# A change to a kernel

A Trainium2 kernel in Tile for eight cores. Each change is traced through the code before it is run; then its result is given, and at the end why.

## The inputs

From the reference program:

~~~python
kernel_name = 'mk_prb_d1_jaxref_r4_fc8c6e'
_drawn_inputs = setup_float32
def setup_float32(seed: int=0):
    np.random.seed(seed)
    _w = jnp.asarray
    def _L0_attn_setup():
        import jax, jax.numpy as jnp
        import numpy as np
        H = 16
        D_IN = 512
        D_H = D_IN // H
        key = jax.random.key(0)
        k1, k2, k3 = jax.random.split(key, 3)
        b, L = (2, 512)
        x = jax.random.normal(k1, (b, L, D_IN), dtype=jnp.float32)
        W_qkv = jax.random.normal(k2, (3 * D_IN, D_IN), dtype=jnp.float32) * D_IN ** (-0.5)
        W_o = jax.random.normal(k3, (D_IN, D_IN), dtype=jnp.float32) * D_IN ** (-0.5)
        return {'x': x, 'W_qkv': W_qkv, 'W_o': W_o}
    _L0_attn_in = _L0_attn_setup()
    def _L0_ffn_setup():
        import jax, jax.numpy as jnp
        import numpy as np
        EPS = 1e-06
        Q_B = 128.0
        def layer_norm(x):
            mean = jnp.mean(x, axis=-1, keepdims=True)
            var = jnp.var(x, axis=-1, keepdims=True)
            return (x - mean) / jnp.sqrt(var + EPS)
        def absmax_quant(x):
            gamma = jnp.max(jnp.abs(x), axis=-1, keepdims=True)
            x_hat = jnp.clip(x * Q_B / gamma, -Q_B + EPS, Q_B - EPS)
            return x_hat * gamma / Q_B
        def ternarize_weights(w):
            gamma = jnp.mean(jnp.abs(w))
            return jnp.sign(jnp.round(w / (gamma + EPS))) * gamma
        def bitlinear(x, w):
            xn = layer_norm(x)
            x_hat = xn + jax.lax.stop_gradient(absmax_quant(xn) - xn)
            w_hat = w + jax.lax.stop_gradient(ternarize_weights(w) - w)
            return jnp.einsum('bsd,od->bso', x_hat, w_hat)
        key = jax.random.key(0)
        k1, k2, k3 = jax.random.split(key, 3)
        B, S, D = (4, 512, 512)
        x = jax.random.normal(k1, (B, S, D), dtype=jnp.float32)
        w_fc = jax.random.normal(k2, (4 * D, D), dtype=jnp.float32) / np.sqrt(D)
        w_proj = jax.random.normal(k3, (D, 4 * D), dtype=jnp.float32) / np.sqrt(4 * D)
        return {'x': x, 'w_fc': w_fc, 'w_proj': w_proj}
    _L0_ffn_in = _L0_ffn_setup()
    _d = {'L0_attn_x': _L0_attn_in['x'], 'L0_attn_W_qkv': _L0_attn_in['W_qkv'], 'L0_attn_W_o': _L0_attn_in['W_o'], 'L0_ffn_w_fc': _L0_ffn_in['w_fc'], 'L0_ffn_w_proj': _L0_ffn_in['w_proj']}
    _x0 = _d['L0_attn_x']
    _d['L0_attn_x'] = jax.random.normal(jax.random.fold_in(jax.random.key(0), 1), (8, 1024, 512), dtype=_x0.dtype)
    del _x0
    return _d
def setup_float32(seed=0):
    import zlib
    import numpy as np
    out = dict(_drawn_inputs(seed))
    spreads = {}
    factors = {}
    for name, (base, spread) in spreads.items():
        noise = np.random.default_rng([zlib.crc32(name.encode()), seed]).standard_normal(out[name].shape)
        drawn = base * np.exp(spread * noise) if base else spread * noise
        out[name] = jnp.asarray(drawn.astype(out[name].dtype))
    for name, factor in factors.items():
        out[name] = (out[name] * factor).astype(out[name].dtype)
    return out
def setup_inputs():
    return {k: jnp.asarray(v).astype(jnp.bfloat16) for k, v in setup_float32(0).items()}
~~~

## The kernel

This version passes the check below.

~~~python
from contextlib import ExitStack
from concourse import bass, mybir
from concourse.libnrt import get_dma_mask_from_physical
from concourse.masks import make_identity
from concourse.replica_groups import CoreAddress, logical_to_physical_core_id
F32, BF16 = mybir.dt.float32, mybir.dt.bfloat16
AF, ALU, AX = mybir.ActivationFunctionType, mybir.AluOpType, mybir.AxisListType
ET = mybir.EngineType
ALL8 = [list(range(8))]
CORES = ("core_a", "core_b", "hbm")
def input_shard_spec():
    return {
        "L0_attn_x": (CORES, None, None),
        "L0_ffn_w_fc": (CORES, None),
        "L0_ffn_w_proj": (None, CORES),
    }
def route(arm, src, dst):
    base = arm.logical - arm.logical % 8
    s = logical_to_physical_core_id(base + src, arm.node_id_4)
    d = logical_to_physical_core_id(base + dst, arm.node_id_4)
    a = CoreAddress.from_physical(d)
    return a.pnc, a.rid, get_dma_mask_from_physical(s, d)
def kernel(tc, ins, outs):
    nc = tc.nc
    x, wqkv, wo = ins["L0_attn_x"], ins["L0_attn_W_qkv"], ins["L0_attn_W_o"]
    wfc, wproj, out = ins["L0_ffn_w_fc"], ins["L0_ffn_w_proj"], outs[0]
    S32 = 32 ** -0.5
    with (
        ExitStack() as stack,
        tc.sbuf_pool(name="per", bufs=1) as per,
        tc.sbuf_pool(name="ov", bufs=1) as ov,
        tc.sbuf_pool(name="wk", bufs=2) as wk,
        tc.psum_pool(name="ps", bufs=3) as ps,
        tc.psum_pool(name="pm", bufs=1) as pm,
        tc.tile_pool(name="dr", bufs=1, space=bass.MemoryType.DRAM) as dr,
        tc.manual_schedule(engines={ET.PE, ET.Activation, ET.DVE, ET.Pool, ET.SP}),
    ):
        x_sb = per.tile([128, 2, 4, 512], BF16, name="x_sb")
        xnT = per.tile([128, 4, 1024], BF16, name="xnT")
        s2b = per.tile([128, 1024], F32, name="s2b")
        woT = per.tile([128, 4, 512], BF16, name="woT")
        wfcA = per.tile([128, 8, 1024], BF16, name="wfcA")
        wpA = per.tile([128, 8, 1024], BF16, name="wpA")
        KT = per.tile([128, 12 * 342], BF16, name="KT")
        V33 = per.tile([128, 32, 4, 33], BF16, name="V33")
        O = per.tile([128, 8, 512], BF16, name="O")
        ident = per.tile([128, 128], BF16, name="ident")
        ones_b = per.tile([128, 128], BF16, name="ones_b")
        ones_f = per.tile([128, 128], F32, name="ones_f")
        mv = per.tile([128, 8, 2], F32, name="mv")
        r1 = per.tile([128, 8], F32, name="r1")
        nmr1 = per.tile([128, 8], F32, name="nmr1")
        s2 = per.tile([128, 8], F32, name="s2")
        s2p = per.tile([128, 2, 8], BF16, name="s2p")
        tmp8 = per.tile([128, 8], F32, name="tmp8")
        part = per.tile([128, 2], F32, name="part")
        partA = per.tile([128, 8, 2], F32, name="partA")
        psm = per.tile([128, 2], F32, name="psm")
        ngam = per.tile([128, 2], F32, name="ngam")
        thr = per.tile([128, 2], F32, name="thr")
        nthr = per.tile([128, 2], F32, name="nthr")
        eps5 = per.tile([128, 1], F32, name="eps5")
        m2 = per.tile([128, 4, 2], F32, name="m2")
        bq = per.tile([128, 4], F32, name="bq")
        negC = per.tile([128, 4], F32, name="negC")
        blk = per.tile([128, 4], BF16, name="blk")
        eps6 = per.tile([128, 1], F32, name="eps6")
        Rb = per.tile([128, 512], F32, name="Rb")
        off = [0]
        def early(shape, name, at=None):
            n = 2
            for s in shape[1:]:
                n *= s
            if at is not None:
                return ov.tile(shape, BF16, name=name, offset=at)
            t = ov.tile(shape, BF16, name=name, offset=off[0])
            off[0] += (n + 31) // 32 * 32
            return t
        wraw = early([128, 12, 512], "wraw")
        wT = early([128, 4, 1536], "wT")
        woraw = early([128, 4, 512], "woraw")
        wfraw = early([128, 2, 512], "wfraw")
        wpraw = early([128, 4, 256], "wpraw")
        QN = early([128, 12 * 342], "QN")
        Vc = early([128, 32, 128], "Vc")
        sqs = early([128, 2, 1024], "sq")
        vsb2 = [early([114, 1536], f"vsb{i}") for i in range(2)]
        wfT = early([128, 4, 256], "wfT", 0)
        wpT = early([128, 2, 512], "wpT", 2048)
        wfq = early([128, 1024], "wfq", 4096)
        wpq = early([128, 1024], "wpq", 6144)
        dg = early([128, 2, 8, 128], "dg", 8192)
        xr = x[0].rearrange("(jh p a) d -> jh p a d", jh=2, a=4)
        wr = wqkv.rearrange("(et p) d -> p et d", p=128)
        nc.sync.dma_start(out=x_sb[:, 0, 0:2], in_=xr[0, :, 0:2])
        nc.scalar.dma_start(out=x_sb[:, 0, 2:4], in_=xr[0, :, 2:4])
        nc.sync.dma_start(out=wraw[:, 0:4], in_=wr[:, 0:4])
        nc.scalar.dma_start(out=wraw[:, 4:8], in_=wr[:, 4:8])
        nc.sync.dma_start(out=wraw[:, 8:12], in_=wr[:, 8:12])
        nc.sync.dma_start(out=x_sb[:, 1], in_=xr[1])
        nc.sync.dma_start(out=wfraw[:], in_=wfc.rearrange("(k p) d -> p k d", p=128))
        nc.sync.dma_start(out=wpraw[:], in_=wproj.rearrange("(k p) f -> p k f", p=128))
        nc.sync.dma_start(out=woraw[:], in_=wo.rearrange("(k p) d -> p k d", p=128))
        nc.scalar.preload_act_table_set("natural_log_exp_and_others")
        make_identity(nc, ident[:])
        nc.vector.memset(ones_b[:], 1.0)
        nc.vector.memset(ones_f[:], 1.0)
        nc.vector.memset(eps5[:], 1e-5)
        nc.vector.memset(blk[:], 0.0)
        for b in range(4):
            nc.vector.memset(blk[32 * b : 32 * b + 32, b : b + 1], 1.0)
        nc.vector.memset(eps6[:], 1e-6)
        nc.vector.memset(V33[:, :, :, 32:33], 1.0)
        early_ps = [True]
        mi_n, hold = [0], [None]
        def mi(shape, dt, name):
            if early_ps[0]:
                return ps.tile(shape, dt, name=name, tag="s")
            mi_n[0] += 1
            tag = {"ma": "mb", "mb": "ma"}[hold[0]] if hold[0] else ("ma", "mb")[mi_n[0] % 2]
            return pm.tile(shape, dt, name=name, tag=tag, bufs=1)
        def mm(o, l, r, st, sp):
            nc.tensor.matmul(o, lhsT=l, rhs=r, start=st, stop=sp)
        def copy(eng, o, i):
            if eng is nc.scalar:
                nc.scalar.activation(o, i, AF.Copy)
            else:
                eng.tensor_copy(o, i)
        xn_tiles = {}
        def ln_half(jh, eng):
            c = slice(4 * jh, 4 * jh + 4)
            for a in range(4):
                st = wk.tile([128, 6], F32, name="bst")
                nc.vector.bn_stats(st[:], x_sb[:, jh, a])
                nc.vector.bn_aggr(mv[:, 4 * jh + a], st[:])
            v = mv[:, c, 1]
            nc.scalar.activation(tmp8[:, c], v, AF.Ln, bias=eps5[:])
            nc.scalar.activation(r1[:, c], tmp8[:, c], AF.Exp, scale=-0.5)
            nc.vector.scalar_tensor_tensor(nmr1[:, c], mv[:, c, 0], -1.0, r1[:, c], ALU.mult, ALU.mult)
            for a in range(4):
                t = 4 * jh + a
                xn = wk.tile([128, 512], BF16, name="xn", bufs=4)
                eng.tensor_scalar(xn[:], x_sb[:, jh, a], r1[:, t : t + 1], nmr1[:, t : t + 1], ALU.mult, ALU.add)
                xn_tiles[jh, a] = xn
        def ln2():
            nc.vector.tensor_tensor(s2[:], r1[:], r1[:], ALU.mult)
            nc.vector.tensor_tensor(s2[:], s2[:], mv[:, :, 1], ALU.mult)
            nc.scalar.activation(s2[:], s2[:], AF.Ln, bias=eps6[:])
            nc.scalar.activation(s2[:], s2[:], AF.Exp, scale=-0.5)
            nc.vector.tensor_copy(s2p[:, 0], s2[:])
            nc.vector.tensor_tensor(s2p[:, 1], s2[:], s2p[:, 0], ALU.subtract)
            for i in range(2):
                for jh in range(2):
                    c = slice(4 * jh, 4 * jh + 4)
                    nc.gpsimd.tensor_tensor(dg[:, i, c], ident[:].unsqueeze(1).to_broadcast([128, 4, 128]),
                                            s2p[:, i, c].unsqueeze(2).to_broadcast([128, 4, 128]), ALU.mult)
        def s2bc(jh):
            p = mi([128, 4, 128], F32, "pmb")
            for i in range(2):
                mm(p[:], ones_b[:], dg[:, i, 4 * jh : 4 * jh + 4], i == 0, i == 1)
            nc.vector.tensor_copy(s2b[:].rearrange("q (jh p a) -> q jh a p", jh=2, a=4)[:, jh], p[:])
        def xT(jh, a0, dst, engs, pool=None):
            p = mi([128, 2, 4, 128], BF16, "pmt")
            for i in range(2):
                for dc in range(4):
                    nc.tensor.transpose(p[:, i, dc], xn_tiles[jh, a0 + i][:, dc * 128 : dc * 128 + 128], ident[:])
            d = dst[:].rearrange("q dc (jh p a) -> q jh a dc p", jh=2, a=4)
            for i in range(2):
                copy(engs[i], d[:, jh, a0 + i], p[:, i])
        def wtrans(et0, eng):
            p = mi([128, 2, 4, 128], BF16, "pmw")
            for i in range(2):
                for dc in range(4):
                    nc.tensor.transpose(p[:, i, dc], wraw[:, et0 + i, dc * 128 : dc * 128 + 128], ident[:])
            copy(eng, wT[:].rearrange("q dc (et e) -> q et dc e", e=128)[:, et0 : et0 + 2], p[:])
        bounds = [0, 86, 171, 257, 342]
        qk_eng = [0]
        def qkproj(ch, et0, engs):
            t0, t1 = bounds[ch], bounds[ch + 1]
            n = t1 - t0
            p = mi([128, 2, 2, 86], F32, "pmq")
            for qk in range(2):
                for e in range(2):
                    for dc in range(4):
                        b = 341 * qk
                        mm(p[:, qk, e, :n], wT[:, dc, (et0 + e) * 128 : (et0 + e) * 128 + 128],
                           xnT[:, dc, b + t0 : b + t1], dc == 0, dc == 3)
            for qk, dst in ((0, QN), (1, KT)):
                d = dst[:].rearrange("q (t e) -> q e t", e=12)[:, et0 : et0 + 2, t0:t1]
                copy(engs[qk], d, p[:, qk, :, :n])
        def norms(ch):
            sq = sqs
            nm = wk.tile([128, 2], F32, name="nm", bufs=1)
            dq = wk.tile([128, 2, 128], BF16, name="dq", bufs=1)
            def n1():
                q, k = QN[:, 1024 * ch : 1024 * ch + 1024], KT[:, 4 + 1024 * ch : 1028 + 1024 * ch]
                nc.vector.tensor_tensor(sq[:, 0], q, q, ALU.mult)
                nc.vector.tensor_tensor(sq[:, 1], k, k, ALU.mult)
            def n2():
                p = mi([128, 2, 8, 4], F32, "pmn")
                for i in range(2):
                    for t in range(8):
                        mm(p[:, i, t], sq[:, i, 128 * t : 128 * t + 128], blk[:], True, True)
                nc.vector.tensor_reduce(nm[:], p[:].rearrange("p i t b -> p i (t b)"), AX.X, ALU.max)
                for i in range(2):
                    nc.vector.tensor_scalar(dq[:, i], ident[:], nm[:, i : i + 1], None, ALU.mult)
            def n3():
                p = mi([128, 2, 128], F32, "pmd")
                mm(p[:], ones_b[:], dq[:], True, True)
                nc.vector.tensor_reduce(m2[:, ch], p[:], AX.X, ALU.max)
                e = bq[:, ch : ch + 1]
                nc.vector.tensor_scalar(e, m2[:, ch, 0:1], m2[:, ch, 1:2], 1e-30, ALU.mult, ALU.add)
                nc.scalar.activation(e, e, AF.Ln)
                nc.scalar.activation(e, e, AF.Exp, scale=0.5)
                nc.vector.tensor_scalar(e, e, -1.02 * S32, 70.0, ALU.mult, ALU.add)
                nc.vector.tensor_scalar(negC[:, ch : ch + 1], e, 0.0, None, ALU.min)
                ready.add(ch)
            return n1, n2, n3
        ready = set()
        qd = {}
        QR = {}
        def qstore(ch):
            t = dr.tile([128, 1024], BF16, name=f"qd{ch}")
            nc.sync.dma_start(out=t[:], in_=QN[:, 1024 * ch : 1024 * ch + 1024])
            qd[ch] = t
        def qload(ch, qc):
            t = per.tile([128, 2, 1024], BF16, name="QR", bufs=4)
            src = qd[ch][:].rearrange("(a d) j -> d a j", a=4)
            for rg in range(4):
                nc.sync.dma_start(out=t[32 * rg : 32 * rg + 32], in_=src[:, 2 * qc : 2 * qc + 2])
            QR[ch, qc] = t
        vd = dr.tile([342, 1536], BF16, name="vd")
        vsbs = {}
        def vproj(vt, ec, eng=None):
            if ec == 0:
                vsbs[vt] = vsb2[vt % 2]
            p = mi([114, 512], F32, "pmv")
            tk = 682 + 114 * vt
            for dc in range(4):
                mm(p[:], xnT[:, dc, tk : tk + 114], wT[:, dc, ec * 512 : ec * 512 + 512], dc == 0, dc == 3)
            copy(eng or nc.vector, vsbs[vt][:, ec * 512 : ec * 512 + 512], p[:])
            if ec == 2:
                nc.sync.dma_start(out=vd[114 * vt : 114 * vt + 114], in_=vsbs[vt][:])
                h0, h1 = ((0, 10), (10, 20), (20, 32))[vt]
                vf = vd[:].flatten()[1024 : 1024 + 16384 * 32].rearrange("(hh p e) -> p hh e", p=128, e=128)
                nc.sync.dma_start(out=Vc[:, h0:h1], in_=vf[:, h0:h1])
                nc.gpsimd.tensor_copy(V33[:, h0:h1, :, 0:32], Vc[:, h0:h1].rearrange("q h (b d) -> q h b d", b=4))
        Pt = {}
        def step(segs):
            P = per.tile([128, 4, 512], BF16, name="P", bufs=6)
            w = 512 // len(segs)
            h0 = segs[0][1]
            for pair in range(2):
                s = ps.tile([128, 2, 512], F32, name="s", tag="s")
                for n, (c, h, half) in enumerate(segs):
                    q = QR[h // 4, min(c, 1)]
                    jq = 256 * (h % 4) + (128 if c == 3 else 0)
                    j = 4 + 256 * h + 128 * half
                    for i in range(2):
                        b = 2 * pair + i
                        sl = slice(32 * b, 32 * b + 32)
                        rhs = q[sl, :, jq : jq + 256] if c == 0 else q[sl, (0, 0, 1, 1)[c], jq : jq + w]
                        mm(s[:, i, n * w : n * w + w], KT[sl, j : j + 128], rhs, True, True)
                nc.scalar.activation(P[:, 2 * pair : 2 * pair + 2], s[:], AF.Exp, scale=S32, bias=negC[:, h0 // 4 : h0 // 4 + 1])
            for n, (c, h, half) in enumerate(segs):
                Pt[c, h, half] = (P, n * w, w)
        tiles_of = {0: (0, 1, 2, 3), 1: (4, 5), 2: (6,), 3: (7,)}
        def pv(c, hs):
            ts = tiles_of[c]
            p = mi([128, 4, 33], F32, "pmo")
            n = 0
            for h in hs:
                for i in range(len(ts)):
                    for half in range(2):
                        P, o, w = Pt[c, h, half]
                        for b in range(4):
                            mm(p[:, n], P[:, b, o + 128 * i : o + 128 * i + 128], V33[:, 2 * h + half, b],
                               half == 0 and b == 0, half == 1 and b == 3)
                    n += 1
            rl = wk.tile([128, 4, 1], F32, name="rl")
            nc.vector.reciprocal(rl[:, :n], p[:, :n, 32:33])
            if len(hs) == 1:
                o, q, l = O[:, ts[0] : ts[0] + n, 32 * hs[0] : 32 * hs[0] + 32], p[:, :n, 0:32], rl[:, :n]
            else:
                o = O[:, ts[0], 32 * hs[0] : 32 * hs[0] + 32 * n].rearrange("q (h d) -> q h d", h=n)
                q, l = p[:, :n, 0:32], rl[:, :n]
            nc.vector.tensor_tensor(o, q, l.to_broadcast([128, n, 32]), ALU.mult)
        hT = None
        def ffn1(ft, t2):
            r, k = ft // 2, ft % 2
            p = mi([128, 512], F32, "pmf")
            for dc in range(4):
                mm(p[:], wfcA[:, r, dc * 256 + 128 * k : dc * 256 + 128 * k + 128], xnT[:, dc, 512 * t2 : 512 * t2 + 512], dc == 0, dc == 3)
            nc.vector.tensor_tensor(hT[:, t2, ft], p[:], s2b[:, 512 * t2 : 512 * t2 + 512], ALU.mult)
        AA, VV = (nc.scalar, nc.scalar), (nc.vector, nc.vector)
        ln_half(0, nc.vector)
        for i in range(4):
            wtrans(2 * i, nc.scalar)
        xT(0, 0, xnT, VV)
        xT(0, 2, xnT, VV)
        for i in range(4, 6):
            wtrans(2 * i, nc.scalar)
        for i in range(3):
            qkproj(0, 2 * i, AA)
        ln_half(1, nc.vector)
        for i in range(3, 6):
            qkproj(0, 2 * i, AA)
        qstore(0)
        qload(0, 0)
        n1, n2, n3 = norms(0)
        n1()
        for i in range(3):
            qkproj(1, 2 * i, AA)
        for i, raw in enumerate((wfraw, wpraw)):
            pos = wk.tile([128, 1024], BF16, name="pos", bufs=1)
            nc.scalar.activation(pos[:], raw[:].rearrange("q a b -> q (a b)"), AF.Abs, accum_out=part[:, i : i + 1])
        def g_exchange():
            with tc.collective(replica_groups=ALL8, shared_outs=[partA[:]], sems=1) as cc:
                (rv,) = cc.sems
                inc = cc.remote_dma_broadcast_einops(partA[:], part[:], remote_sem=rv, repeat="R p f -> S p R f")
                cc.wait_inc(rv, inc, acquire=[partA[:]])
        g_exchange()
        xT(1, 0, xnT, VV)
        n2()
        for i in range(3, 6):
            qkproj(1, 2 * i, AA)
        xT(1, 2, xnT, AA)
        n3()
        qstore(1)
        qload(1, 0)
        def fc_trans():
            p = mi([128, 4, 2, 128], BF16, "pmx")
            for k in range(2):
                for dc in range(4):
                    nc.tensor.transpose(p[:, dc, k], wfraw[:, k, dc * 128 : dc * 128 + 128], ident[:])
            nc.vector.tensor_copy(wfT[:].rearrange("q dc (k f) -> q dc k f", k=2), p[:])
            p = mi([128, 2, 4, 128], BF16, "pmy")
            for k in range(2):
                for oc in range(4):
                    nc.tensor.transpose(p[:, k, oc], wpraw[:, oc, k * 128 : k * 128 + 128], ident[:])
            nc.vector.tensor_copy(wpT[:].rearrange("q k (oc o) -> q k oc o", oc=4), p[:])
        fc_trans()
        for ec in range(3):
            vproj(0, ec, nc.scalar)
        def gamma():
            nc.vector.tensor_reduce(psm[:], partA[:].rearrange("p r f -> p f r"), AX.X, ALU.add)
            p = mi([128, 2], F32, "pmg")
            mm(p[:], ones_f[:], psm[:], True, True)
            nc.vector.tensor_scalar(ngam[:], p[:], -(2.0 ** -20), None, ALU.mult)
            nc.vector.tensor_scalar(thr[:], ngam[:], -0.5, 0.5e-6, ALU.mult, ALU.add)
            nc.vector.tensor_scalar(nthr[:], thr[:], -1.0, None, ALU.mult)
        def ternary(i):
            raw, q, dst = ((wfT, wfq, wfcA), (wpT, wpq, wpA))[i]
            flat = raw[:].rearrange("q a b -> q (a b)")
            pos = wk.tile([128, 1024], BF16, name="pos", bufs=1)
            nc.gpsimd.tensor_scalar(pos[:], flat, thr[:, i : i + 1], None, ALU.is_gt)
            nc.gpsimd.tensor_scalar(q[:], flat, nthr[:, i : i + 1], None, ALU.is_lt)
            nc.gpsimd.tensor_tensor(q[:], q[:], pos[:], ALU.subtract)
            with tc.collective(replica_groups=ALL8, shared_outs=[dst[:]], sems=1) as cc:
                (rv,) = cc.sems
                inc = cc.remote_dma_broadcast_einops(dst[:], q[:], remote_sem=rv, repeat="R p f -> S p R f")
                cc.wait_inc(rv, inc, acquire=[dst[:]])
        def wo_trans(k0):
            if True:
                p = mi([128, 2, 4, 128], BF16, "pmz")
                for i in range(2):
                    for dc in range(4):
                        nc.tensor.transpose(p[:, i, dc], woraw[:, k0 + i, dc * 128 : dc * 128 + 128], ident[:])
                nc.vector.tensor_copy(woT[:].rearrange("q dc (k e) -> q k dc e", k=4)[:, k0 : k0 + 2], p[:])
        early_ps[0] = False
        fills = []
        F = lambda c, f: fills.append((c, f))
        def norm_items(ch):
            n1, n2, n3 = norms(ch)
            return [(0, n1), (400, n2), (100, n3)]
        def mix(*cols):
            n = max(map(len, cols))
            for i in range(n):
                for c in cols:
                    if i < len(c):
                        F(*c[i])
        QI = lambda ch: [(750, lambda i=i: qkproj(ch, 2 * i, VV)) for i in range(6)]
        VI = lambda vt: [(1050, lambda ec=ec: vproj(vt, ec)) for ec in range(3)]
        SL = lambda ch: [(0, lambda: (qstore(ch), qload(ch, 0)))]
        mix(QI(2)[:5], norm_items(1))
        F(*QI(2)[5])
        F(100, gamma)
        F(0, lambda: ternary(0))
        F(0, lambda: (qstore(2), qload(2, 0)))
        mix(VI(1), [(0, lambda: ternary(1)), (0, ln2)])
        mix(QI(3), norm_items(2) + [(600, lambda: s2bc(0)), (600, lambda: s2bc(1))])
        F(0, lambda: (qstore(3), qload(3, 0)))
        mix(VI(2), norm_items(3), [(450, lambda: wo_trans(0)), (450, lambda: wo_trans(2))])
        def start_late():
            nonlocal hT
            hT = ov.tile([128, 2, 16, 512], BF16, name="hT", offset=0)
        F(0, start_late)
        F(0, lambda: late_tiles())
        F(0, lambda: rsum1())
        for t2 in range(2):
            for ft in range(16):
                F(1050, lambda ft=ft, t2=t2: ffn1(ft, t2))
        done = [0.0]
        def run_fill(target):
            while fills and done[0] < target:
                c, f = fills.pop(0)
                done[0] += c
                f()
        stepsA = [[(0, h, half)] for h in range(16) for half in range(2)]
        stepsB = [[(1, h, 0), (1, h, 1)] for h in range(16)]
        for c in (2, 3):
            stepsB += [[(c, h + i, half) for i in range(2) for half in range(2)] for h in range(0, 16, 2)]
        pend = []
        def after(segs):
            hs = [h for c, h, half in segs if half == 1]
            if hs:
                pend.append((segs[0][0], hs))
        gel = [False]
        def gelu():
            gel[0] = True
            for jh in range(2):
                for g in range(4):
                    v = hT[:, jh, 4 * g : 4 * g + 4]
                    nc.scalar.activation(v, v, AF.Gelu, scale=ngam[:, 0:1])
            nc.scalar.preload_act_table_set("natural_log_exp_and_others")
        st_sb = per.tile([128, 8, 2], F32, name="st_sb")
        sc = per.tile([128, 8], F32, name="sc")
        nmu = per.tile([128, 8], F32, name="nmu")
        def late_tiles():
            nonlocal t2b, h2s, hs2, ob
            t2b = ov.tile([128, 8, 512], BF16, name="t2b", offset=32768)
            hs2 = ov.tile([128, 8, 512], BF16, name="hs2", offset=40960)
            ob = [ov.tile([128, 512], BF16, name=f"ob{i}", offset=49152 + 1024 * i) for i in range(2)]
            h2s = ov.tile([128, 16, 512], BF16, name="h2", offset=51200)
        t2b = h2s = hs2 = ob = None
        def h_tok(ft, jh, a):
            return hT[:, jh, ft, a:512:4]
        def scratch(jh):
            if jh == 0:
                return h2s[:], hs2[:]
            return wfcA[:].rearrange("q r (k o) -> q (r k) o", k=2), xnT[:].rearrange("q d (k o) -> q (d k) o", k=2)
        def fold(jh, k):
            v = hT[:, jh]
            sq, sm = scratch(jh)
            A = nc.vector.tensor_tensor
            if k < 8:
                eng = nc.vector if k in (3, 7) else nc.gpsimd
                eng.tensor_tensor(sq[:, 2 * k : 2 * k + 2], v[:, 2 * k : 2 * k + 2], v[:, 2 * k : 2 * k + 2], ALU.mult)
            elif k < 12:
                g = 2 * (k - 8)
                A(sq[:, g : g + 2], sq[:, g : g + 2], sq[:, 8 + g : 10 + g], ALU.add)
                A(sm[:, g : g + 2], v[:, g : g + 2], v[:, 8 + g : 10 + g], ALU.add)
            else:
                A(sq[:, 0:4], sq[:, 0:4], sq[:, 4:8], ALU.add)
                A(sm[:, 0:4], sm[:, 0:4], sm[:, 4:8], ALU.add)
        def stats(jh):
            p = mi([128, 4, 2], F32, "pms")
            for a in range(4):
                for i, src in enumerate(scratch(jh)[::-1]):
                    for g in range(4):
                        mm(p[:, a, i : i + 1], src[:, g, a:512:4], ones_b[:, 0:1], g == 0, g == 3)
            nc.vector.tensor_scalar(st_sb[:, 4 * jh : 4 * jh + 4], p[:], 1.0 / 2048, None, ALU.mult)
        def stats_fin2(jh):
            c = slice(4 * jh, 4 * jh + 4)
            mu, ms = st_sb[:, c, 0], st_sb[:, c, 1]
            t = tmp8[:, c]
            nc.vector.tensor_scalar(nmu[:, c], mu, -1.0, None, ALU.mult)
            nc.vector.tensor_tensor(t, mu, mu, ALU.mult)
            nc.vector.tensor_tensor(t, ms, t, ALU.subtract)
            nc.vector.tensor_scalar(t, t, 0.0, None, ALU.max)
            nc.scalar.activation(t, t, AF.Ln, bias=eps6[:])
            nc.scalar.activation(sc[:, c], t, AF.Exp, scale=-0.5)
            nc.vector.tensor_scalar(sc[:, c], sc[:, c], ngam[:, 1:2], None, ALU.mult)
            st_ok.add(jh)
        def rsum1():
            v = wpA[:].rearrange("q r (k o) -> q (r k) o", k=2)
            w = hs2[:]
            nc.gpsimd.tensor_tensor(w, v[:, 0:8], v[:, 8:16], ALU.add)
            for n in (4, 2, 1):
                nc.gpsimd.tensor_tensor(w[:, 0:n], w[:, 0:n], w[:, n : 2 * n], ALU.add)
        def rsum2():
            p = mi([128, 512], F32, "pmr")
            mm(p[:], ones_b[:], hs2[:, 0], True, True)
            nc.vector.tensor_copy(Rb[:], p[:])
        yp = {}
        ysb = {}
        def ffn2(t, part_, tag="ma"):
            a, jh = t // 2, t % 2
            if part_ == 0:
                yp[t] = pm.tile([128, 512], F32, name="yp", tag=tag, bufs=1)
                hold[0] = tag
            p = yp[t]
            for ft in range(4 * part_, 4 * part_ + 4):
                mm(p[:], h_tok(ft, jh, a), wpA[:, ft // 2, (ft % 2) * 512 : (ft % 2) * 512 + 512], ft == 0, ft == 15)
            if part_ == 3:
                hold[0] = None
                c = 4 * jh + a
                u = wk.tile([128, 512], F32, name="u", bufs=4)
                yp[t] = u
                if jh in st_ok:
                    comb(t, p)
                else:
                    nc.vector.tensor_copy(u[:], p[:])
                    raw.append(t)
        st_ok, raw = set(), []
        def comb_raw(jh):
            for t in [t for t in raw if t % 2 == jh][:1]:
                raw.remove(t)
                comb(t)
        def comb(t, src=None):
            a, jh = t // 2, t % 2
            c, u = 4 * jh + a, yp[t]
            nc.vector.scalar_tensor_tensor(u[:], Rb[:], nmu[:, c : c + 1], (src or u)[:], ALU.mult, ALU.add)
            merge(t, lambda o, base: nc.vector.scalar_tensor_tensor(o, u[:], sc[:, c : c + 1], base, ALU.mult, ALU.add), ("f",))
            yp[t] = None
        parts = {t: set() for t in range(8)}
        def merge(t, add, got):
            a, jh = t // 2, t % 2
            base = t2b[:, t] if parts[t] else x_sb[:, jh, a]
            parts[t].update(got)
            if len(parts[t]) < 5:
                add(t2b[:, t], base)
                return
            o = ob[t % 2]
            add(o[:], base)
            send(t, o)
        oTs = {}
        def otrans(t, d0, d1):
            p = mi([128, 4, 128], BF16, "pmot")
            for dc in range(d0, d1):
                nc.tensor.transpose(p[:, dc], O[:, t, dc * 128 : dc * 128 + 128], ident[:])
            oT = wk.tile([128, 4, 128], BF16, name="oT", bufs=3)
            nc.vector.tensor_copy(oT[:, d0:d1], p[:, d0:d1])
            oTs[t] = oT
        def oproj(t, d0, d1):
            a, jh = t // 2, t % 2
            oT = oTs[t]
            q = mi([128, 512], F32, "pmop")
            for dc in range(d0, d1):
                mm(q[:], oT[:, dc], woT[:, dc], dc == d0, dc == d1 - 1)
            merge(t, lambda o, base: nc.vector.tensor_tensor(o, q[:], base, ALU.add), range(d0, d1))
        def send(t, ob_):
            a, jh = t // 2, t % 2
            rv = col.sems[t]
            for arm in tc.SwitchCoreId([ET.Pool, ET.SP], n=128):
                me = arm.logical % 8
                pnc, rid, mask = route(arm, me, 0)
                col.remote_dma(gd[t, me], ob_[:], remote_sem=rv, pid=pnc, routing_id=rid, dma_engine_mask=mask)
                if me == 0:
                    n = sum(bin(route(arm, q, 0)[2]).count("1") for q in range(8))
                    col.wait_inc(rv, n, acquire=[gd[t]])
                    nc.sync.dma_start(out=o_t[a, jh], in_=gd[t])
        gd = nc.dram_tensor("gath", [8, 8, 128, 512], BF16)
        o_t = out.rearrange("r (jh p a) d -> a jh r p d", jh=2, a=4)
        col = None
        def open_gather():
            nonlocal col
            col = stack.enter_context(tc.collective(replica_groups=ALL8, shared_outs=[gd[:]], sems=8))
        def OP(t, d0=0, d1=4):
            F(100 * (d1 - d0), lambda: otrans(t, d0, d1))
            F(262 * (d1 - d0), lambda: oproj(t, d0, d1))
        F(300, rsum2)
        F(0, gelu)
        F(0, open_gather)
        def first_pair():
            for pt in range(4):
                for a in range(2):
                    ffn2(2 * a, pt, ("ma", "mb")[a])
        for t in range(5):
            if t < 4:
                F(250, lambda t=t: otrans(t, 0, 4))
            if t > 0:
                F(1050, lambda t=t: oproj(t - 1, 0, 4))
        F(8400, first_pair)
        F(0, lambda: sides.extend(side))
        order = [(0, 1), (1, 1), (2, 0), (2, 1), (3, 0), (3, 1)]
        ops = []
        for n, (a, jh) in enumerate(order):
            ops += [(1050, lambda t=2 * a + jh, pt=pt, n=n: ffn2(t, pt, ("ma", "mb")[n % 2])) for pt in range(4)]
        side = [(0, lambda: [fold(j, k) for j in range(2) for k in range(8)])]
        for jh in range(2):
            side += [(1200, lambda jh=jh, k=k: fold(jh, k)) for k in range(8, 13)]
            side += [(300, lambda jh=jh: stats(jh)), (700, lambda jh=jh: stats_fin2(jh))]
            side += [(1300, lambda jh=jh: comb_raw(jh))] * 3
        for it in ops:
            F(*it)
        sides = []
        def run_side(budget):
            while sides and budget > 0:
                c, f = sides.pop(0)
                budget -= c
                f()
        GEL = 13000
        tot = sum(c for c, _ in fills)
        rate = (tot + 3000 - GEL) / 62
        done[0] = 0.0
        steps = stepsA + stepsB
        for i, segs in enumerate(steps):
            c, h = segs[0][:2]
            while (h // 4, min(c, 1)) not in QR or h // 4 not in ready:
                if c:
                    qload(h // 4, 1)
                else:
                    cc, f = fills.pop(0)
                    done[0] += cc
                    f()
            g0 = gel[0]
            step(segs)
            run_fill(rate * (i + 0.5) + GEL * g0)
            while pend and i >= 5:
                pv(*pend.pop(0))
            run_side(1700)
            after(segs)
            run_fill(rate * (i + 1) + GEL * g0)
            if i == 32 + 17:
                F(250, lambda: otrans(4, 0, 4))
                F(250, lambda: otrans(5, 0, 4))
                F(1050, lambda: oproj(4, 0, 4))
                F(1050, lambda: oproj(5, 0, 4))
            if i == 32 + 25:
                OP(6)
            if i == 32 + 30:
                OP(7, 0, 3)
        run_fill(1e18)
        while pend:
            pv(*pend.pop(0))
        run_side(1e18)
        OP(7, 3, 4)
        run_fill(1e18)
        assert not raw and all(len(p) == 5 for p in parts.values())
        stack.close()
~~~

## The check

Each version is built for the chip and then run in the instruction-level simulator with its race detector on. The run must end, and the outputs must be finite and agree with the reference within bounds. A version can fail by a data race, a semaphore race, a deadlock, NaN or inf, wrong values, a read of memory that it has not written, or a refusal by the build. The simulator fills memory that was never written with NaN and refuses most reads of bytes that still belong to an earlier tile. Tile gives a tile its slot at its first write; tiles of one tag take their slots in the order in which the code first writes them, while other ready work may be reordered; a deadlock over slots is found when the kernel is built.

## Change 1, to the kernel above

~~~diff
--- before.py
+++ after.py
@@ -149,11 +149,10 @@
             nc.scalar.activation(s2[:], s2[:], AF.Exp, scale=-0.5)
             nc.vector.tensor_copy(s2p[:, 0], s2[:])
             nc.vector.tensor_tensor(s2p[:, 1], s2[:], s2p[:, 0], ALU.subtract)
-            for i in range(2):
-                for jh in range(2):
-                    c = slice(4 * jh, 4 * jh + 4)
-                    nc.gpsimd.tensor_tensor(dg[:, i, c], ident[:].unsqueeze(1).to_broadcast([128, 4, 128]),
-                                            s2p[:, i, c].unsqueeze(2).to_broadcast([128, 4, 128]), ALU.mult)
+        def diag(k):
+            i, c = k // 2, slice(4 * (k % 2), 4 * (k % 2) + 4)
+            nc.vector.tensor_tensor(dg[:, i, c], ident[:].unsqueeze(1).to_broadcast([128, 4, 128]),
+                                    s2p[:, i, c].unsqueeze(2).to_broadcast([128, 4, 128]), ALU.mult)
         def s2bc(jh):
             p = mi([128, 4, 128], F32, "pmb")
             for i in range(2):
@@ -388,8 +387,10 @@
         F(0, lambda: ternary(0))
         F(0, lambda: (qstore(2), qload(2, 0)))
         mix(VI(1), [(0, lambda: ternary(1)), (0, ln2)])
-        mix(QI(3), norm_items(2) + [(600, lambda: s2bc(0)), (600, lambda: s2bc(1))])
+        mix(QI(3), norm_items(2), [(0, lambda k=k: diag(k)) for k in range(4)])
         F(0, lambda: (qstore(3), qload(3, 0)))
+        F(600, lambda: s2bc(0))
+        F(600, lambda: s2bc(1))
         mix(VI(2), norm_items(3), [(450, lambda: wo_trans(0)), (450, lambda: wo_trans(2))])
         def start_late():
             nonlocal hT
@@ -577,9 +578,11 @@
         ops = []
         for n, (a, jh) in enumerate(order):
             ops += [(1050, lambda t=2 * a + jh, pt=pt, n=n: ffn2(t, pt, ("ma", "mb")[n % 2])) for pt in range(4)]
-        side = [(0, lambda: [fold(j, k) for j in range(2) for k in range(8)])]
+        side = [(1700, lambda: [fold(j, k) for j in range(2) for k in range(8)])]
+        side += [(1700, lambda: None)] * 3
         for jh in range(2):
             side += [(1200, lambda jh=jh, k=k: fold(jh, k)) for k in range(8, 13)]
+            side += [(1700, lambda: None)] * 2
             side += [(300, lambda jh=jh: stats(jh)), (700, lambda jh=jh: stats_fin2(jh))]
             side += [(1300, lambda jh=jh: comb_raw(jh))] * 3
         for it in ops:
@@ -595,6 +598,11 @@
         rate = (tot + 3000 - GEL) / 62
         done[0] = 0.0
         steps = stepsA + stepsB
+        def early_op(t, d0, d1):
+            items = [(250, lambda: otrans(t, d0, d1)), (0, lambda: oproj(t, d0, d1))]
+            if len(fills) > 1:
+                items.insert(1, fills.pop(0))
+            fills[0:0] = items
         for i, segs in enumerate(steps):
             c, h = segs[0][:2]
             while (h // 4, min(c, 1)) not in QR or h // 4 not in ready:
@@ -613,14 +621,12 @@
             after(segs)
             run_fill(rate * (i + 1) + GEL * g0)
             if i == 32 + 17:
-                F(250, lambda: otrans(4, 0, 4))
-                F(250, lambda: otrans(5, 0, 4))
-                F(1050, lambda: oproj(4, 0, 4))
-                F(1050, lambda: oproj(5, 0, 4))
+                early_op(4, 0, 4)
+                early_op(5, 0, 4)
             if i == 32 + 25:
-                OP(6)
+                early_op(6, 0, 4)
             if i == 32 + 30:
-                OP(7, 0, 3)
+                early_op(7, 0, 3)
         run_fill(1e18)
         while pend:
             pv(*pend.pop(0))
~~~

### Trace

1. The diff, in order.
   - `ln2` loses four GpSimd writes of `dg`. `diag(k)` makes them on VectorE.
   - The fill list places `diag` beside `QI(3)`, and moves `s2bc(0)` and `s2bc(1)` behind `qstore(3)`.
   - `side` gains weight: the squares item costs 1700 instead of 0, three empty 1700 items follow, and two more precede each `stats`. This shifts `stats`, `stats_fin2` and `comb_raw`, and with them tag `u` (bufs=4).
   - `early_op` puts `otrans`/`oproj` at the front of `fills` at i = 49, 57 and 62; it touches `oT` (bufs=3) and PSUM tags `ma`/`mb`.

2. `diag`: k = 0 gives i=0, c=0:4; k = 1 gives i=0, c=4:8; k = 3 gives i=1, c=4:8. The four trips cover all of `dg`. Operands are SBUF bf16 with [128,4,128] shapes, legal on VectorE, and `ident` and `s2p` both start at partition 0. Is `s2p` written first? `ln2` sits in the earlier `mix(VI(1), ...)`. Both `s2bc` fills come after all four `diag` items, and `s2b` is first read by `ffn1` later still. This place holds.

3. `dg` lies at ov offset 8192, inside the early `wraw` (12·512·2 = 12288 bytes). Its readers, the `wtrans` calls, are all issued before the fills. `hT` over `dg` starts after `s2bc` in fill order. No fault appears here.

4. The fill costs decide where the later items fall. `QI(2)`, norms and `gamma`: 5100. `VI(1)`: 8250. `QI(3)` and norms: 13250. `s2bc`: 14450. `VI(2)`, norms and `wo_trans`: 19000. 32 `ffn1`: 52600. `rsum2`: 52900. `otrans`/`oproj` of tiles 0..3: 58100. `first_pair`: 66500. 24 `ffn2` items: 91700. So `rate = (91700 + 3000 - 13000) / 62` = 1317.74.

5. Now the steps. At i=39 the last target is 52709.7, so `rsum2` runs and done = 52900. At i=40 the first target is 53368, so `gelu` and `open_gather` run; `g0` was read before and is False. At i=41 `g0` is True and the first target is 41.5·1317.74 + 13000 = 67686. This runs the rest of the projections, `first_pair` and `sides.extend(side)`, then two `ffn2` items. The side list starts in `run_side(1700)` of i=41.

6. `early_op` at i=49: the first call gives [otr4, X, opr4, ...]; the second pops otr4 and gives [otr5, otr4, opr5, X, opr4, ...]. Are O columns ready? c=1 ends at step 47 and its `pv` runs in step 48, so tiles 4 and 5 are complete. Two `oT` are outstanding against three slots. For tile 6, c=2 ends at step 55 and `pv` runs at 56, before i=57. For tile 7, dc 0..2 need heads 0..11, whose last `pv` runs at i=62. While an `ffn2` group holds one PSUM tag, `mi` takes the other. Nothing fails here.

7. Does the longer `side` affect tag `u`? Each `ffn2` with `part_ == 3` makes `u = wk.tile(..., name="u", bufs=4)`. If `jh in st_ok` fails, it executes `nc.vector.tensor_copy(u[:], p[:])` and `raw.append(t)`. That `u` is read only by `comb(t)`, issued by `comb_raw`, which follows `stats_fin2`.

8. Side schedule by hand, budget 1700 each step without carry:
   - i=41: squares (1700).
   - i=42, 43, 44: one empty item each.
   - i=45: fold 8 (500 left), fold 9.
   - i=46: folds 10, 11.
   - i=47: fold 12 (500 left), first empty item.
   - i=48: second empty item, budget exactly 0.
   - i=49: `stats(0)`, `stats_fin2(0)`, first `comb_raw(0)`.

   Before the change the same list reached `stats_fin2(0)` at i=43 and `comb_raw(0)` at i=44.

9. Allocation of `u`: `first_pair` makes u for t=0 and t=2. Op 3 makes t=1, op 7 makes t=3, op 11 makes t=4. All four slots are full after op 7, since at that time `st_ok` is empty and t=0, 2, 1, 3 stand in `raw`.

10. When does op 11 run? Done before it is 66500 + 11·1050 = 78050. The last target of i=48 is 49·1317.74 + 13000 = 77569; op 10 starts at 77000, brings done to 78050, and stops. The first target of i=49 is 49.5·1317.74 + 13000 = 78228, above 78050. So op 11 runs in the first `run_fill` of i=49. In the loop body that call precedes `run_side(1700)`, so it comes before `stats(0)`, `stats_fin2(0)` and any `comb_raw`.

11. Consequence: at op 11 `0 in st_ok` is false, so the fifth raw `u` is first written by a VectorE `tensor_copy`. Its slot belongs to t=0, whose last reader is `comb(0)`: a VectorE `scalar_tensor_tensor` reading `u` and a merge. That is issued later in program order. `tc.manual_schedule` names `ET.DVE`, so VectorE keeps code order; the Trainium skill states that the ACT/DVE queues are strict FIFO. The copy waits for a release that stands behind it on its own queue.

12. Could a release come otherwise? The other three slots (t=2, 1, 3) wait for combs issued later still. `comb_raw` is the only path that reads raw tiles, and no `comb` of jh=1 precedes either. The cycle does not close by luck of timing.

13. Weighing: `diag`, the `s2bc` move and `early_op` keep their order. The padded side list pushes the first `comb_raw` behind the fifth `u`, a cycle fixed by program order alone. Expected first: a deadlock over the slots of `u`, found at the build.

Verdict before the run: it deadlocks (chance of passing: 6 in 100).

### Result

The version deadlocked.

~~~text
concourse.bass_interp.DeadlockException: Deadlock detected!
Tile u_2942 (needed by I-2943, InstTensorCopy from kernel.py::504) is waiting for a slot of tag 'u' (without tag= or offset=, a tile's tag is its name) of pool 'wk' (bufs=4); all of that tag's slots are held by u_2568, u_2574, u_2662, u_2802.
Tile pms_2964 (needed by I-2965, InstMatmult from kernel.py::123) is waiting for a slot of tag 'ma' of pool 'pm' (bufs=1); all of that tag's slots are held by yp_2828.
If the tiles on a line above must be live at the same time, raise bufs= for their tag or give some of them another tag.
Core 0, ins I-2962, InstReciprocal from kernel.py::280 deadlocked waiting for instruction I-2943, InstTensorCopy from kernel.py::504 to start in instruction I-2962
Core 0, ins I-2963, InstTensorTensor from kernel.py::286 deadlocked waiting for instruction I-2962, InstReciprocal from kernel.py::280 to complete in instruction I-2963
Core 0, ins I-2966, InstMatmult from kernel.py::123 deadlocked waiting for instruction I-2965, InstMatmult from kernel.py::123 to start in instruction I-2966
Core 0, ins I-2967, InstMatmult from kernel.py::123 deadlocked waiting for instruction I-2966, InstMatmult from kernel.py::123 to start in instruction I-2967
Core 0, ins I-2971, InstMatmult from kernel.py::123 deadlocked waiting for instruction I-2970, InstMatmult from
~~~

## Trying a fix

Steps 8 to 11 found this: u_2942, first written by I-2943, is their fifth raw `u`, and u_2568, u_2574, u_2662, u_2802 are t=0, 2, 1, 3. The wait on yp_2828 follows. The padding before `stats(0)` must go, since another 2048-byte slot overflows SBUF.

~~~diff
--- before.py
+++ after.py
@@ -583,5 +583,5 @@
         for jh in range(2):
             side += [(1200, lambda jh=jh, k=k: fold(jh, k)) for k in range(8, 13)]
-            side += [(1700, lambda: None)] * 2
+            side += [(1700, lambda: None)] * (2 * jh)
             side += [(300, lambda jh=jh: stats(jh)), (700, lambda jh=jh: stats_fin2(jh))]
             side += [(1300, lambda jh=jh: comb_raw(jh))] * 3
~~~

`stats_fin2(0)` now comes at i=47 and the combs of t=0 and t=2 at i=48, before op 11 at i=49, which then combs directly. Tile 5 is raw from i=52, when tags 1, 3, 5 fill three slots; the half-1 combs at i=54 and 55 clear them before tiles 6 and 7. No memory is added. The remaining risk is a fault in `diag` or `early_op` that the deadlock hid; their order appears sound. Chance of passing: 88 in 100.

The patched version passed the check.

The pass confirms that two fewer empty items before `stats(0)` let the slots of `u` be freed in time. It cures the fault for the check but gives up that padding and brings `stats(1)` forward too. "The padding before `stats(0)` must go" is too strong: by count, dropping the `* 3` padding would also serve. "tags 1, 3, 5" are tiles t = 1, 3, 5 of one tag. The patched version was not run on a chip.

## Why change 1 failed

By the check's text, a tile takes its slot at its first write, and the tiles of one tag are first written in code order. A copy into a full tag therefore cannot wait for a `comb` that stands behind it in VectorE's order. Before the change the combs of t = 0 and t = 2 came at i=44, five steps before t = 4's last part.

On a chip. The build stops while the instructions are being ordered, so no program exists and nothing reaches a chip.

The trace in hindsight. Steps 8 to 11 decided it, and they hold: the side schedule, the fill targets and the order of `run_fill` before `run_side` recount exactly. In step 11, "Its slot belongs to t=0" was an inference; the message lists four holders without saying which would be reused. Its claim that VectorE keeps code order was inferred from `tc.manual_schedule`; the message agrees, with `InstReciprocal` waiting for that copy to start. The patched version keeps `diag`, the moved `s2bc`, `early_op` and the rest of the padding, so its pass bears out, for the simulator, that step 6 overlooked no second fault.

To carry over. When a change delays work that frees tiles of a tag, here by padding a side list, and `tc.manual_schedule` keeps the writing engine in code order, step both schedules together and, at each first write of a tile of that tag, count the tiles whose last reader comes later in code order on that same engine: with the new tile they must not exceed `bufs`. Mind which list runs first within a step.
